# Retimed start-up and per-group schedule: later block write-back, casts issued ahead of the norm work, split down-code semaphore, moved mix, row, blend and next-group steps

A Trainium2 kernel in raw Bass, reviewed for correctness before it was run.

## The reference

~~~python
import numpy as np
import jax
import jax.numpy as jnp
def _softmax(x, axis=-1):
    return jax.nn.softmax(x, axis=axis)
def _gelu(x):
    return jax.nn.gelu(x, approximate=True)
def _silu(x):
    return jax.nn.silu(x)
def _sigmoid(x):
    return jax.nn.sigmoid(x)
def _layernorm(x, axis=-1, eps=1e-05):
    m = jnp.mean(x, axis=axis, keepdims=True)
    v = jnp.var(x, axis=axis, keepdims=True)
    return (x - m) / jnp.sqrt(v + eps)
def _scatter_add(tgt, idx, src, axis=0):
    return tgt.at[idx].add(src)
def _segment_sum(src, seg, n):
    return jax.ops.segment_sum(src, seg, n)
kernel_name = 'mk_recurrent_d1_jaxref_r4_18acc3'
def setup_inputs(seed: int=0):
    np.random.seed(seed)
    _w = jnp.asarray
    def _L0_attn_setup():
        import jax, jax.numpy as jnp
        import numpy as np
        B, T, V, D = (4, 512, 512, 128)
        key = jax.random.key(seed)
        ks = jax.random.split(key, 8)
        x = jax.random.normal(ks[0], (B, T, V), dtype=jnp.float32)
        Wq = 0.02 * jax.random.normal(ks[1], (V, D), dtype=jnp.float32)
        Wk = 0.02 * jax.random.normal(ks[2], (3, V, D), dtype=jnp.float32)
        Wv = 0.02 * jax.random.normal(ks[3], (3, V, D), dtype=jnp.float32)
        Wo = 0.02 * jax.random.normal(ks[4], (D, V), dtype=jnp.float32)
        Wg = 0.02 * jax.random.normal(ks[5], (V, 3), dtype=jnp.float32)
        decay_logits = jnp.array([0.0, 3.0, 5.0], dtype=jnp.float32)
        out_scale = jnp.float32(0.1)
        return {'x': x, 'Wq': Wq, 'Wk': Wk, 'Wv': Wv, 'Wo': Wo, 'Wg': Wg, 'decay_logits': decay_logits, 'out_scale': out_scale}
    _L0_attn_in = _L0_attn_setup()
    def _L0_ffn_setup():
        import jax, jax.numpy as jnp
        import numpy as np
        HIDDEN = 512
        INTER = 1376
        LUT_SIZE = 16
        def _ghost_linear(x, idx, lut):
            w = lut[idx]
            return jnp.einsum('bsh,oh->bso', x, w)
        key = jax.random.key(seed)
        k_x, k_lut, k_g, k_u, k_d = jax.random.split(key, 5)
        x = jax.random.normal(k_x, (2, 1024, HIDDEN), dtype=jnp.float32)
        lut = jax.random.normal(k_lut, (LUT_SIZE,), dtype=jnp.float32) * 0.02
        gate_idx = jax.random.randint(k_g, (INTER, HIDDEN), 0, LUT_SIZE, dtype=jnp.int32)
        up_idx = jax.random.randint(k_u, (INTER, HIDDEN), 0, LUT_SIZE, dtype=jnp.int32)
        down_idx = jax.random.randint(k_d, (HIDDEN, INTER), 0, LUT_SIZE, dtype=jnp.int32)
        return {'x': x, 'lut': lut, 'gate_idx': gate_idx, 'up_idx': up_idx, 'down_idx': down_idx}
    _L0_ffn_in = _L0_ffn_setup()
    _d = {'L0_attn_x': _L0_attn_in['x'], 'L0_attn_Wq': _L0_attn_in['Wq'], 'L0_attn_Wk': _L0_attn_in['Wk'], 'L0_attn_Wv': _L0_attn_in['Wv'], 'L0_attn_Wo': _L0_attn_in['Wo'], 'L0_attn_Wg': _L0_attn_in['Wg'], 'L0_attn_decay_logits': _L0_attn_in['decay_logits'], 'L0_attn_out_scale': _L0_attn_in['out_scale'], 'L0_ffn_lut': _L0_ffn_in['lut'], 'L0_ffn_gate_idx': _L0_ffn_in['gate_idx'], 'L0_ffn_up_idx': _L0_ffn_in['up_idx'], 'L0_ffn_down_idx': _L0_ffn_in['down_idx']}
    _x0 = _d['L0_attn_x']
    _d['L0_attn_x'] = jax.random.normal(jax.random.fold_in(jax.random.key(seed), 1), (8, 1024, 512), dtype=_x0.dtype)
    del _x0
    return _d
def reference(L0_attn_x, L0_attn_Wq, L0_attn_Wk, L0_attn_Wv, L0_attn_Wo, L0_attn_Wg, L0_attn_decay_logits, L0_attn_out_scale, L0_ffn_lut, L0_ffn_gate_idx, L0_ffn_up_idx, L0_ffn_down_idx):
    def _L0_attn_ref(x, Wq, Wk, Wv, Wo, Wg, decay_logits, out_scale):
        import jax, jax.numpy as jnp
        import numpy as np
        B, T, V, D = (4, 512, 512, 128)
        Tn = x.shape[1]
        q = x @ Wq
        gate = jax.nn.softmax(x @ Wg, axis=-1)
        pos = jnp.arange(Tn)
        diff = pos[None, :] - pos[:, None]
        causal = (diff > 0).astype(x.dtype)
        expn = jnp.maximum(diff - 1, 0).astype(x.dtype)
        blended = jnp.zeros(q.shape, dtype=x.dtype)
        for i in range(3):
            k = x @ Wk[i]
            v = x @ Wv[i]
            decay = jax.nn.sigmoid(decay_logits[i])
            w = decay ** expn * causal
            scores = jnp.einsum('btd,bsd->bts', q, k) * w[None]
            retrieved = jnp.einsum('bts,bsd->btd', scores, v)
            blended = blended + gate[..., i:i + 1] * retrieved
        return blended @ Wo * out_scale
    def _L0_ffn_ref(x, lut, gate_idx, up_idx, down_idx):
        import jax, jax.numpy as jnp
        import numpy as np
        HIDDEN = 512
        INTER = 1376
        LUT_SIZE = 16
        def _ghost_linear(x, idx, lut):
            w = lut[idx]
            return jnp.einsum('bsh,oh->bso', x, w)
        gate = _ghost_linear(x, gate_idx, lut)
        up = _ghost_linear(x, up_idx, lut)
        h = jax.nn.silu(gate) * up
        return _ghost_linear(h, down_idx, lut)
    x = L0_attn_x
    xn = _layernorm(x, axis=-1)
    s = _L0_attn_ref(xn, L0_attn_Wq, L0_attn_Wk, L0_attn_Wv, L0_attn_Wo, L0_attn_Wg, L0_attn_decay_logits, L0_attn_out_scale)
    g = _silu(_L0_ffn_ref(xn, L0_ffn_lut, L0_ffn_gate_idx, L0_ffn_up_idx, L0_ffn_down_idx))
    x = x + s * g
    return x
_drawn_inputs = setup_inputs
def setup_inputs(seed=0):
    import zlib
    import numpy as np
    out = dict(_drawn_inputs(seed))
    spreads = {}
    factors = {}
    for name, (base, spread) in spreads.items():
        noise = np.random.default_rng([zlib.crc32(name.encode()), seed]).standard_normal(out[name].shape)
        drawn = base * np.exp(spread * noise) if base else spread * noise
        out[name] = jnp.asarray(drawn.astype(out[name].dtype))
    for name, factor in factors.items():
        out[name] = (out[name] * factor).astype(out[name].dtype)
    return out
~~~

## The kernel before

This version passed the check below.

Parts that the change does not touch are left out, as marked.

~~~python
from contextlib import ExitStack
import concourse.bass as bass
from concourse import mybir
ALU = mybir.AluOpType
ACT = mybir.ActivationFunctionType
AX = mybir.AxisListType
F32 = mybir.dt.float32
F16 = mybir.dt.float16
I32 = mybir.dt.int32
RADD = bass.bass_isa.ReduceOp.add
P = 128
BANK = 512
GT = 4
GRP = GT * P
NLUT = 16
CG = 4
QR = P // CG
XP = 9
WP = 8
FP = 14
TP = 14
QP = -14
SP = -16
HP = -(5 + 2 * WP + XP)
def attention_ffn_kernel(nc, x, idx, lut, wq, wk, wv, wo, wg, decay_logits, out_scale, out):
    NTOK, V = x.shape
    D = wq.shape[1]
    NH = wk.shape[0]
    KC = V // P
    F = 1376
    FC = -(-F // P)
    FM = [min(P, F - m * P) for m in range(FC)]
    T = 1024
    NB = NTOK // T
    GPB = T // GRP
    assert GPB == 2 and KC == 4 and D == P and V == BANK and NH == 3
    NBLK = idx.shape[0]
    UNR = 3
    SLOTS = 6
    HALF = GRP // 2
    HV = V // 2
    NSET = -(-FC // 2)
    NP = 7
    NPG = NSET * NP
    MS = [[m for m in (2 * s, 2 * s + 1) if m < FC] for s in range(NSET)]
    MW = [P * len(ms) for ms in MS]
# ... lines 47 to 49 left out
    OP = [-QP, -QP, -QP - SP, XP]
    W_DOWN = 2 * KC * F
    assert NBLK * BANK >= W_DOWN + FC * V
    QKV = (1 + 2 * NH) * D + NH
    CK, CV, CGT = D, (1 + NH) * D, (1 + 2 * NH) * D
    HD = NH * D
    VB = [2, 3, 0, 1]
    TILES = [0, 2, 1, 3]
    DOWN = [3, 2, 1, 0]
    whole = W_DOWN // BANK + 1
    UNITS = [("down", b) for b in range(whole, whole + 7)]
    SETS = [5, 2, 3, 4, 1, 0]
    BASE = {}
    for s in SETS:
        if s == NSET - 1:
            BASE[s] = len(UNITS) - 1
            UNITS += [("last", 1), ("last", 0)]
        else:
            BASE[s] = len(UNITS)
            UNITS += [("quad", s, A21), ("quad", s, A22), ("quad", s, A11), ("quad", s, A12)]
    UNITS += [("down", b) for b in range(whole + 7, whole + 10)] + [("ends",)]
    NU = len(UNITS)
    EARLY = {s: n // 2 for n, s in enumerate(SETS)}
    def spans(c, col, w):
        found = []
        while w:
            n = min(w, BANK - col % BANK)
            found.append((c, col // BANK, col % BANK, n))
            c, col, w = c + n, col + n, w - n
        return found
    COLUMNS = {"ends": [(NU - 1, 0, W_DOWN, 2 * P), (NU - 1, 2 * P, (whole + 10) * BANK, 2 * P)]}
# ... lines 81 to 85 left out
    NCAST = {key: sum(len(spans(*cols[1:])) for cols in columns) for key, columns in COLUMNS.items()}
    SUM = {S1: (A21, 1, A22), S3: (A11, -1, A21), S2: (S1, -1, A11), S4: (A12, -1, S2)}
    SUMT = {T1: ("B12", "B11"), T3: ("B22", "B12"), T2: ("B22", T1), T4: ("B21", T2)}
    BANK_OF = {S1: 0, S2: 1, S3: 2, S4: 3}
    BANK_OFT = {T1: 0, T2: 1, T3: 2, T4: 3}
    PIECES = {}
    for s in SETS:
        for op, a, b in ((S4, 6, 7), (S1, 2, 3), (S3, 3, 4), (S2, 4, 5)):
            PIECES.setdefault(BASE[s] + a, []).append((s, op, 0))
            PIECES.setdefault(BASE[s] + b, []).append((s, op, 1))
    q = BASE[SETS[-2]]
    for op, a in ((T1, 4), (T3, 5), (T2, 6), (T4, 8)):
        PIECES.setdefault(q + a, []).append((None, op, 0))
        PIECES.setdefault(q + a + 1, []).append((None, op, 1))
    for p in PIECES.values():
        p.sort(key=lambda piece: -piece[2])
    ORDERED = [piece for u in range(NU) for piece in PIECES.get(u, ())]
    NTH = {piece: n for n, piece in enumerate(ORDERED)}
    BUSY = {}
    before = {}
    for n, (s, op, part) in enumerate(ORDERED):
        bank = (BANK_OFT if s is None else BANK_OF)[op]
        if part == 0:
            BUSY[s, op] = before.get(bank, 0)
        else:
            before[bank] = n + 1
    STORED, HELD = [], {}
    n = 0
    for u in UNITS:
        if u[0] == "last":
            n += 4
            for op in ((A11, A12), (A21, A22))[u[1]]:
                HELD[NSET - 1, op] = n
        else:
            n += 4 if u[0] == "ends" else 2
            if u[0] == "quad":
                HELD[u[1], u[2]] = n
        STORED.append(n)
    WRITES = {}
    for s in SETS:
        for op, u in ((A22, 1), (A11, 2), (A12, 3), (S1, 3), (S3, 4), (S2, 5), (S4, 7)):
            WRITES.setdefault(BASE[s] + u + SLOTS + 1, []).append((s, op))
    with ExitStack() as ctx:
        def sb(name, shape, dt):
            return ctx.enter_context(nc.sbuf_tensor(name, shape, dt))
        def ps(name, dt=F32):
            return ctx.enter_context(nc.psum_tensor(name, [P, BANK], dt))
        def sem(name):
            return ctx.enter_context(nc.semaphore(name))
        wd_hi = sb("wd_hi", [P, FC * V], F16)
        wd_lo = sb("wd_lo", [P, FC * V], F16)
        a_hi = sb("a_hi", [P, KC, QKV], F16)
        a_lo = sb("a_lo", [P, KC, QKV], F16)
        wo_hi = sb("wo_hi", [P, V], F16)
        wo_lo = sb("wo_lo", [P, V], F16)
        ring = sb("ring", [P, 2, NP, 2, BANK], F16)
        x_sb = sb("x_sb", [P, 2, GT, V], F32)
        xp = sb("xp", [P, 2, V], F32)
        xhat_half = sb("xhat_half", [P, GT, 2, V], F16)
        xt = sb("xt", [P, 2, 2 * KC, GRP], F16)
        xt_hi, xt_lo = xt[:, :, 0:KC], xt[:, :, KC:2 * KC]
        tt = sb("tt", [P, 4, HV], F32)
# ... lines 148 to 161 left out
        fade_rows = nc.dram_tensor("fade_rows", [NH, 2 * P], F32, kind="Internal")
        codes16 = nc.dram_tensor("codes16", [NU, QR, CG * BANK], F16, kind="Internal")
        blocks = nc.dram_tensor("blocks", [NSET, NP, P, 2, BANK], F16, kind="Internal")
# ... lines 165 to 170 left out
        fade_v = sb("fade_v", [P, NH], F32)
        nhalf = sb("nhalf", [P, GT], F32)
        WO, LUT = 4, 5
        amax = sb("amax", [P, 6], F32)
        gsum = sb("gsum", [P, 5], F32)
        ebits = sb("ebits", [P, 6], I32)
        up_e = sb("up_e", [P, 6], I32)
# ... lines 178 to 188 left out
        moments = sb("moments", [P, GT, 2], F32)
        var = sb("var", [P, GT], F32)
        rstd = sb("rstd", [P, GT], F32)
        logit = sb("logit", [P, GT, NH], F32)
        lmax = sb("lmax", [P, GT], F32)
# ... lines 194 to 214 left out
        HB = FC * GRP * 2
        sizes = dict(h_hi=HB, h_lo=HB, cb=5 * BANK * 4, qk=(1 + NH) * GRP * 4, v=GT * HD * 4, vb=GT * HD * 4,
                     kn=GT * HD * 4, ph=HD * 4, bl=GRP * 4, mp=2 * HD * 4)
        build = UNR * CG * CG * BANK * 2
        region = sb("region", [P, max(sum(sizes.values()), build + KC * QKV * 4) // 4], F32)
        at = {}
# ... lines 221 to 232 left out
        XC, YC, ZC, SC = (cb[:, 0], cb[:, 1]), cb[:, 2], cb[:, 3], cb[:, 4]
# ... lines 234 to 239 left out
        vb32 = xp[:, 0, 0:HD]
        n_oh = UNR * CG * CG * BANK // 2
        onehot = region[:, 0:n_oh].bitcast(F16).rearrange("p (u j q c) -> p u j q c", u=UNR, j=CG, q=CG)
        a32 = region[:, n_oh:n_oh + KC * QKV].rearrange("p (k c) -> p k c", k=KC)
        wo32 = q32
        a21 = tt[:, 0:2].rearrange("p c v -> p (c v)").bitcast(F16).rearrange("p (s c) -> p s c", s=2)
        n_ix = CG * BANK // 2
        spare = x_sb[:, 1].rearrange("p t v -> p (t v)")
        codes = [spare[:, n:n + n_ix].bitcast(F16).rearrange("p (q c) -> p q c", q=CG) for n in (0, n_ix)]
        for half in (xt[:, 1].rearrange("p k t -> p (k t)"), chalf[:, :, :, :].rearrange("p a s v -> p (a s v)")):
            codes += [half[:, n:n + CG * BANK].rearrange("p (q c) -> p q c", q=CG) for n in (0, CG * BANK)]
        assert len(codes) == SLOTS
        def landed(b):
            return 16 * (b // SLOTS + (b % SLOTS >= UNR))
        FB = [ps("F1"), ps("F2"), ps("F3"), ps("F4")]
        B = [ps("B0"), ps("B1"), ps("B2"), ps("B3")]
        LUHI = [FB[0], FB[1]]
        LULO = [FB[2], FB[3]]
        s_x = [sem("x_in0"), sem("x_in1")]
        s_y = [sem(f"y_out{t}") for t in range(GT)]
        s_first = [sem(f"first_codes{u}") for u in range(UNR)]
        s_idx = [sem(f"codes_in{u}") for u in range(SLOTS)]
        s_cast_down = sem("down_codes_cast")
        s_cast_set = {s: sem(f"set_codes_cast{s}") for s in SETS}
        s_cast_ends = sem("end_codes_cast")
        s_w = sem("qkv_in")
        s_wo = sem("wo_in")
        s_small = sem("lut_in")
        s_par = sem("parameters_in")
        s_const = sem("const_ready")
        s_eye = sem("signed_eyes_ready")
        s_cstep = sem("const_step")
        s_init = sem("init_step")
        s_sq = sem("squares_ready")
        s_gsum = sem("norms_ready")
        s_lscale = sem("lut_scales_ready")
        s_osc = sem("out_scale_step")
        s_scale = sem("scales_ready")
        s_dec = sem("decay_step")
        s_pow = sem("power_step")
        s_pick = sem("pick_ready")
        s_row = sem("fade_rows_written")
        s_mrow = sem("mask_rows_in")
# ... lines 283 to 294 left out
        s_mv = sem("moments_done")
        s_var = sem("var_done")
        s_rstd = sem("rstd_done")
        s_xh = sem("xhat_ready")
        s_xhi = sem("xhat_hi_ready")
# ... lines 300 to 341 left out
        s_h1 = sem("h1_ready")
        s_h2 = sem("h2_ready")
        s_hh1 = sem("h1_hi_ready")
        s_hh2 = sem("h2_hi_ready")
        s_hl1 = sem("h1_lo_ready")
        s_hl2 = sem("h2_lo_ready")
        s_pf = sem("ffn_in_psum")
        s_pso = sem("attn_in_psum")
        s_g = sem("g_ready")
        s_y1 = sem("product_ready")
        s_yr = sem("y_ready")
        x_v = x.rearrange("(n t p) v -> n p t v", t=GT, p=P)
        out_v = out.rearrange("(n t p) v -> n p t v", t=GT, p=P)
        f_up = scale_up[:, :].bitcast(F32)
        f_down = scale_down[:, :].bitcast(F32)
        f_hf = scale_hf[:, :].bitcast(F32)
        SCORES = {2: 0, 12: 1, 24: 2, 34: 3}
        RETRIEVE = {6: 0, 17: 1, 29: 2}
        PROBS = {3: 0, 13: 1, 25: 2}
        LOWPR = {4: 0, 14: 1, 26: 2}
        MIX = {9: 0, 20: 1, 30: 2}
        MIXSUM = {10: 0, 21: 1, 31: 2}
        UPDATE = {9: 0, 18: 1, 32: 2}
        ROWS1 = {11: 0, 23: 1, 33: 2}
        ROWS2 = {12: 0, 24: 1, 34: 2}
        BLEND = {16: 0, 28: 1, 38: 2}
        EXP, GATES = 0, 4
        XHAT = {10: 0, 16: 1, 26: 2, 27: 3}
        XLOW = {11: 0, 17: 1, 27: 2, 28: 3}
        XPOSE = {15: 0, 20: 1, 31: 2, 32: 3}
        XSUM = {17: 0, 28: 1}
        XSUMHI = {18: 0, 29: 1}
        XSUMLO = {19: 0, 31: 1}
        PARTS = ((0, CK), (CK, CV), (CV, CGT), (CGT, QKV))
        NSM = 6
        NMIX = 2 * NH
        NRS = 8
        NMS = 3
        NTT = 4
        MATS = [0, 1, 2, 3, WO]
        SQUARE_AT = {6: 0, 7: 1, 8: 2, 9: 3, 10: WO}
        HIGH_AT = {18: 0, 19: 1, 21: 2, 23: 3, 25: WO}
        LOW_AT = {20: 0, 21: 1, 23: 2, 25: 3, 27: WO}
        SCALES_AT = 16
        NORM_AT = 4
        XHAT_AT = {7: 0, 9: 1, 11: 2, 13: 3}
        XLOW_AT = {8: 0, 10: 1, 12: 2, 14: 3}
        WEIGHTS_AT = {4: 0, 5: 1, 6: 2, 7: 3}
        XPOSE_AT = {16: 0, 18: 1, 20: 2, 22: 3}
        FREE = 1
        def row_group(i, g):
            return i * GPB + (GPB - 1 - g)
        def width(s):
            return 2 * MW[s]
        def held(s, op, hl):
            if s is not None:
                return (a21 if op == A21 else ring[:, s % 2, op])[:, hl, 0:width(s)]
            if op in SUMT:
                return xtc[:, 8 * hl + 2 * op:8 * hl + 2 * op + 2, :]
            k, c = 2 * (op[1] == "2"), HALF * (op[2] == "2")
            return xt[:, 0, KC * hl + k:KC * hl + k + 2, c:c + HALF]
        block = ctx.enter_context(nc.Block())
        @block.sync
        def _(sp):
            for t in range(GT):
                sp.sem_inc(s_y[t], 16 * FREE)
            for par in range(2):
                for p in range(NP):
                    sp.sem_inc(s_ring[par][p], 16 * FREE)
# ... lines 411 to 419 left out
                if n == 0:
                    sp.dma_start(a32[:, :, 0:D], wq.rearrange("(c p) d -> p c d", p=P)).then_inc(s_w, 16)
                    sp.dma_start(a32[:, :, CGT:QKV], wg.rearrange("(c p) d -> p c d", p=P)).then_inc(s_w, 16)
                    sp.dma_start(wo32[:, :], wo).then_inc(s_wo, 16)
                else:
                    h = n - 1
                    sp.dma_start(a32[:, :, CK + h * D:CK + (h + 1) * D],
                                 wk[h].rearrange("(c p) d -> p c d", p=P)).then_inc(s_w, 16)
                    sp.dma_start(a32[:, :, CV + h * D:CV + (h + 1) * D],
                                 wv[h].rearrange("(c p) d -> p c d", p=P)).then_inc(s_w, 16)
            def transpose(dst, src, done):
                sp.sem_inc(s_go, 1)
                sp.dma_start_transpose(dst, src).then_inc(done, 16)
            def transpose_x(par, j, n):
                t = TILES[j]
                sp.wait_ge(s_xlo, n)
                transpose(xt[:, par, :, t * P:(t + 1) * P], xhat_half[:, t].rearrange("p s v -> p (s v)"), s_xt[t])
            def load_codes(b):
                u = UNITS[b]
                if u[0] == "down":
                    sp.wait_ge(s_cast_down, 16 * (1 + (b >= BASE[SETS[-1]])))
                elif u[0] == "ends":
                    sp.wait_ge(s_cast_ends, 16 * NCAST["ends"])
                else:
                    s = u[1] if u[0] == "quad" else NSET - 1
                    sp.wait_ge(s_cast_set[s], 16 * NCAST[s])
                if b >= SLOTS:
                    sp.wait_ge(s_oh, CG * (b - SLOTS + 1))
                rows = codes16[b].unsqueeze(1).broadcast_to([QR, CG, CG * BANK])
                sp.dma_start(codes[b % SLOTS].rearrange("p q c -> p (q c)"), rows).then_inc(s_idx[b % SLOTS], 16)
            def write_block(s, op):
                if (s, op) in HELD:
                    sp.wait_ge(s_wst, HELD[s, op])
                else:
                    sp.wait_ge(s_sum, NTH[s, op, 1] + 1)
                w = width(s)
                sp.dma_start(blocks[s, op][:, :, 0:w], ring[:, s % 2, op, :, 0:w]).then_inc(s_wr[s % 2][op], 16)
            for b in range(UNR, NU + SLOTS + 2):
                if b < NU:
                    load_codes(b)
                if b in WEIGHTS_AT:
                    load_weights(WEIGHTS_AT[b])
                if b in XPOSE_AT:
                    transpose_x(0, XPOSE_AT[b], XPOSE_AT[b] + 1)
                for s, op in WRITES.get(b, ()):
                    write_block(s, op)
            sp.wait_ge(s_oh, CG * NU)
            def load_block(s, op):
                w = width(s)
                sp.dma_start(ring[:, s % 2, op, :, 0:w], blocks[s, op][:, :, 0:w]).then_inc(s_ring[s % 2][op], 16)
            def group(i, g, last):
                gi = i * GPB + g
                if not last:
                    nxt = row_group(i + (g + 1) // GPB, (g + 1) % GPB)
                    for t in DOWN:
                        sp.wait_ge(s_y[t], 16 * (gi + FREE))
                        sp.sem_inc(s_go, 1)
                        sp.dma_start(x_sb[:, 1 - g, t], x_v[nxt][:, t]).then_inc(s_x[1 - g], 16)
                sp.wait_ge(s_qkl, gi * (1 + NH) + 1 + NH)
                for s, half in enumerate((qk_hi, qk_lo)):
                    transpose(k_nat[:, s], half[:, 1:].rearrange("p j t -> p (j t)"), s_kn)
                def blend(n):
                    t = DOWN[n]
                    sp.wait_ge(s_rs, (gi * GT + n + 2) * NRS)
                    transpose(blend_t[:, t], mixed_half[:, n % 2].rearrange("p s d -> p (s d)"), s_bl[t])
                for n in range(NPG):
                    s, op = n // NP, n % NP
                    if s + 2 < NSET or not last:
                        sp.wait_ge(s_pp, gi * NPG + n + 1)
                        load_block((s + 2) % NSET, op)
                    if n in XPOSE and not last:
                        transpose_x(1 - g, XPOSE[n], gi * GT + GT + XPOSE[n] + 1)
                    if n in BLEND:
                        blend(BLEND[n])
                if not last:
                    for pair in range(2):
                        sp.wait_ge(s_tl, gi * 2 + pair + 1)
                        transpose(xtc[:, :, pair * P:(pair + 1) * P], chalf[:, pair].rearrange("p s v -> p (s v)"),
                                  s_xtc)
                for d, t in enumerate(DOWN):
                    if d == 1:
                        blend(GT - 1)
                    sp.wait_ge(s_yr, gi * GT + d + 1 + FREE)
                    sp.sem_inc(s_go, 1)
                    sp.dma_start(out_v[row_group(i, g)][:, t], x_sb[:, g, t]).then_inc(s_y[t], 16)
            for par in range(2):
                for p in range(NP):
                    sp.wait_ge(s_wr[par][p], 16 * NSET // 2)
            with sp.Fori(0, NB - 1) as i:
                for g in range(GPB):
                    group(i, g, False)
            for g in range(GPB):
                group(NB - 1, g, g == GPB - 1)
            for t in range(GT):
                sp.wait_ge(s_y[t], 16 * (NB * GPB + FREE))
        @block.gpsimd
        def _(pool):
            G_ = nc.gpsimd
            pool.sem_inc(s_hl1, 2 * FREE)
            pool.sem_inc(s_hl2, 2 * FREE)
            pool.sem_inc(s_tt, 2 * NTT * FREE)
            pool.sem_inc(s_ms, NMS * FREE)
            for b in range(UNR):
                rows = idx[UNITS[b][1]].rearrange("p q c -> p (q c)").unsqueeze(1).broadcast_to([QR, CG, CG * BANK])
                pool.dma_start(codes[b].rearrange("p q c -> p (q c)"), rows).then_inc(s_first[b], 16)
            def cast(u, c, col, w, done):
                for c, b, at0, n in spans(c, col, w):
                    pool.dma_start(codes16[u].rearrange("r (q c) -> (r q) c", q=CG)[:, c:c + n],
                                   idx[b].rearrange("r q c -> (r q) c")[:, at0:at0 + n]).then_inc(done, 16)
            def cast_down(b0, b1):
                u0, n = UNITS.index(("down", b0)), b1 - b0
                pool.dma_start(codes16[u0:u0 + n].rearrange("b p c -> (b p) c"),
                               idx[b0:b1].rearrange("b p q c -> (b p) (q c)")).then_inc(s_cast_down, 16)
            cast_down(whole + 3, whole + 7)
            G_.iota(pidx[:, :], pattern=[[0, 1]], base=0, channel_multiplier=1).then_inc(s_const, 1)
            G_.memset(eye4, 0.0).then_inc(s_cstep, 1)
            G_.memset(flip[:, :], 0.0).then_inc(s_cstep, 1)
            G_.memset(nhalf[:, :], -0.5).then_inc(s_cstep, 1)
            G_.memset(fade_end, 0.0).then_inc(s_cstep, 1)
            G_.memset(plus[:, :], 0.0).then_inc(s_cstep, 1)
            G_.memset(minus[:, :], 0.0).then_inc(s_cstep, 1)
            pool.wait_ge(s_cstep, 6)
            G_.affine_select(out=eye4, in_=eye4, compare_op=ALU.not_equal, fill=1.0, base=0,
                             pattern=[[-1, CG], [-CG, QR]], channel_multiplier=1).then_inc(s_const, 1)
            G_.affine_select(out=flip[:, :], in_=flip[:, :], compare_op=ALU.not_equal, fill=1.0,
                             base=-(P - 1), pattern=[[1, P]], channel_multiplier=1).then_inc(s_const, 1)
            for m, one in ((plus, 1.0), (minus, -1.0)):
                G_.affine_select(out=m[:, :], in_=m[:, :], compare_op=ALU.not_equal, fill=one, base=0,
                                 pattern=[[-1, P]], channel_multiplier=1).then_inc(s_eye, 1)
            def cast_set(s):
                for u, c, col, w in COLUMNS[s]:
                    cast(u, c, col, w, s_cast_set[s])
            cast_set(SETS[0])
            cast_set(SETS[1])
            pool.wait_ge(s_var, 2)
            G_.tensor_tensor(rstd[:, :], var[:, :], nhalf[:, :], ALU.pow).then_inc(s_rstd, 1)
            cast_set(SETS[2])
            cast_set(SETS[3])
            pool.wait_ge(s_sq, 5)
            G_.partition_all_reduce(gsum[:, :], amax[:, 0:5], P, RADD).then_inc(s_gsum, 1)
            cast_set(SETS[4])
            cast_set(SETS[5])
            cast_down(whole + 7, whole + 10)
            for u, c, col, w in COLUMNS["ends"]:
                cast(u, c, col, w, s_cast_ends)
            G_.iota(fade_s[:, :], pattern=[[0, NH]], base=0, channel_multiplier=1,
                    allow_small_or_imprecise_dtypes=True).then_inc(s_cstep, 1)
            G_.iota(fade_t[:, :], pattern=[[0, NH]], base=P - 1, channel_multiplier=-1,
                    allow_small_or_imprecise_dtypes=True).then_inc(s_cstep, 1)
            G_.memset(fade_tile[:, :], float(P)).then_inc(s_cstep, 1)
            pool.wait_ge(s_dec, 3)
            pool.wait_ge(s_cstep, 9)
            for m in (fade_t, fade_s, fade_tile):
                G_.tensor_tensor(m[:, :], decay[:, :], m[:, :], ALU.pow).then_inc(s_pow, 1)
            with nc.allow_non_contiguous_dma(reason="384 values, once"):
                pool.dma_start(fade_rows[:, P:2 * P], fade_end).then_inc(s_row, 16)
                pool.wait_ge(s_pow, 1)
                pool.dma_start(fade_rows[:, 0:P].rearrange("h t -> t h"), fade_t[:, :]).then_inc(s_row, 16)
                pool.wait_ge(s_row, 32)
                pool.dma_start(mask_up[:, :, :], bass.AP(fade_rows, 1, [[1, P], [2 * P, NH], [1, P]])).then_inc(s_mrow, 16)
            def heads(ap):
                return ap.rearrange("p (h c) -> p h c", h=NH)
            def group(i, g, last):
                gi = i * GPB + g
                if not last:
                    pool.wait_ge(s_var, 2 * gi + 4)
                    G_.tensor_tensor(rstd[:, :], var[:, :], nhalf[:, :], ALU.pow).then_inc(s_rstd, 1)
                def low1(s):
                    c, M, w = gi * NSET + s + 1, FM[MS[s][0]], len(MS[s])
# ... lines 589 to 636 left out
                for n in range(NPG):
# ... lines 638 to 642 left out
                    if n in LOWPR:
                        low_probs(LOWPR[n])
                    if n in MIXSUM:
                        mix_sum(MIXSUM[n])
                    if n in XLOW and not last:
                        x_low(XLOW[n])
                    if n in XSUM and not last:
                        x_sums(XSUM[n])
                    if n in XSUMLO and not last:
                        x_sums_low(XSUMLO[n])
                low1(NSET - 1)
                low2(NSET - 1)
# ... lines 655 to 662 left out
        def _(act):
# ... lines 664 to 672 left out
            def square(n):
                if n == 0:
                    act.wait_ge(s_w, 16 * (2 + 2 * NH))
                if n == WO:
                    act.wait_ge(s_wo, 16)
                    src, dst = wo32[:, :], wo_hi[:, :]
                else:
                    src, dst = a32[:, :, slice(*PARTS[n])], a_hi[:, :, slice(*PARTS[n])]
                nc.scalar.activation(dst, src, ACT.Square, accum_out=amax[:, n:n + 1]).then_inc(s_sq, 1)
            def high(n):
                if n == 0:
                    act.wait_ge(s_scale, 2)
                if n == WO:
                    src, dst = wo32[:, :], wo_hi[:, :]
                else:
                    src, dst = a32[:, :, slice(*PARTS[n])], a_hi[:, :, slice(*PARTS[n])]
                copy(dst, src, scale=f_up[:, n:n + 1]).then_inc(s_ahi, 1)
            def store(b):
# ... lines 691 to 700 left out
                else:
# ... lines 702 to 704 left out
                    for n, op in enumerate(ops):
                        if op == A21:
                            if s != SETS[0]:
                                prev = SETS[SETS.index(s) - 1]
                                act.wait_ge(s_psum, NTH[prev, S3, 0] + 1)
                        elif EARLY[s]:
# ... lines 711 to 713 left out
            def store_sum(s, op, part):
# ... lines 715 to 717 left out
                else:
                    if part == 0 and EARLY[s]:
                        act.wait_ge(s_wr[s % 2][op], 16 * EARLY[s])
                    copy(held(s, op, part), B[BANK_OF[op]][:, 0:width(s)]).then_inc(s_sum, 1)
            for b in range(NU):
                store(b)
                if b in XHAT_AT:
                    x_high(XHAT_AT[b], XHAT_AT[b] + 1)
                for piece in PIECES.get(b, ()):
                    store_sum(*piece)
                if b in SQUARE_AT:
                    square(SQUARE_AT[b])
                if b in HIGH_AT:
                    high(HIGH_AT[b])
            act.wait_ge(s_pmask, 1)
            copy(mask[:, :, :].rearrange("p h t -> p (h t)"), B[3][:, 0:HD], scale=2.0 ** SP).then_inc(s_mask, 1)
            def group(i, g, last):
# ... lines 735 to 788 left out
                for n in range(NPG):
# ... lines 790 to 803 left out
                    if n in PROBS:
                        high_probs(PROBS[n])
                    if n in MIX:
                        mix(MIX[n])
                    if n in XHAT and not last:
                        x_high(XHAT[n], gi * GT + GT + XHAT[n] + 1)
                    if n in XSUMHI and not last:
                        act.wait_ge(s_tt, (gi * 2 + 3 + XSUMHI[n]) * NTT)
                        copy(chalf[:, XSUMHI[n], 0], tt[:, :, :].rearrange("p c v -> p (c v)")).then_inc(s_th, 1)
                high1(NSET - 1)
                high2(NSET - 1)
# ... lines 815 to 829 left out
        def _(dve):
            V_ = nc.vector
# ... lines 832 to 839 left out
            def norm(par, loads, gi):
                def aggregate(t):
                    V_.bn_aggr(moments[:, t], stats[:, t]).then_inc(s_mv, 1)
                def variance(a, b):
                    V_.tensor_scalar(var[:, a:b], moments[:, a:b, 1], 1e-5, 2.0 ** (-2 * XP), ALU.add,
                                     ALU.mult).then_inc(s_var, 1)
                n0 = gi * GT
                dve.wait_ge(s_x[par], loads)
# ... lines 848 to 860 left out
            def xhat_tile(par, gi, j):
                t = TILES[j]
                if j == 0:
                    dve.wait_ge(s_rstd, gi + 1)
                V_.tensor_scalar(xp[:, j % 2], x_sb[:, par, t], moments[:, t, 0:1], rstd[:, t:t + 1],
                                 ALU.subtract, ALU.mult).then_inc(s_xh, 1)
            def x_low(j, n):
# ... lines 868 to 870 left out
            def compare(b):
                u = b % UNR
                if b < UNR:
                    dve.wait_ge(s_first[u], 16)
                else:
                    dve.wait_ge(s_idx[b % SLOTS], landed(b))
                    dve.wait_ge(s_lu, b - UNR + 1)
                for j in range(CG):
                    V_.tensor_scalar(onehot[:, u, j], codes[b % SLOTS], code[:, j:j + 1], None,
                                     ALU.is_equal).then_inc(s_oh, 1)
            def low_part(n, order):
                dve.wait_ge(s_ahi, order + 1)
                if n == WO:
                    src, dst, hi = wo32[:, :], wo_lo[:, :], wo_hi[:, :]
                else:
# ... lines 886 to 914 left out
            step(V_.tensor_reduce(lutcol[:, :], lutpick[:, :, :], AX.X, ALU.add))
            step(V_.tensor_reduce(amax[:, LUT:LUT + 1], lutrow[:, :], AX.X, ALU.max, apply_absolute_value=True))
            exponents(amax[:, LUT:LUT + 1], slice(LUT, LUT + 1), 90.0, 165.0)
            shifted(scale_up[:, LUT:LUT + 1], up_e[:, LUT:LUT + 1], s_lscale)
            dve.wait_ge(s_lscale, 1)
# ... lines 920 to 923 left out
            for j in range(CG):
                V_.tensor_scalar(pick_hi[:, j], eye[:, :], lut_hi32[:, j:j + 1], None, ALU.mult).then_inc(s_pick, 1)
                V_.tensor_scalar(pick_lo[:, j], eye[:, :], lut_lo32[:, j:j + 1], None, ALU.mult).then_inc(s_pick, 1)
            for b in range(NU):
                compare(b)
                if b == 0:
# ... lines 930 to 932 left out
                    V_.reciprocal(decay[:, :], decay[:, :]).then_inc(s_dec, 1)
                if b == NORM_AT:
                    norm(0, 16 * GT, 0)
                if b == 2:
# ... lines 937 to 942 left out
                    shifted(scale_hf[:, :], hf_e[:, :], s_lscale)
                if b in XLOW_AT:
                    x_low(XLOW_AT[b], XLOW_AT[b] + 1)
                if b in XHAT_AT:
                    j = XHAT_AT[b]
                    if j >= 2:
                        dve.wait_ge(s_xlo, j - 1)
                    xhat_tile(0, 0, j)
                if b == SCALES_AT:
                    dve.wait_ge(s_gsum, 1)
                    exponents(gsum[:, :], slice(0, LUT), 40.0, 200.0)
                    shifted(scale_up[:, 0:LUT], up_e[:, 0:LUT], s_scale)
                    down_exponents(slice(0, LUT), FP)
                    shifted(scale_down[:, 0:LUT], down_e[:, 0:LUT], s_scale)
                if b in LOW_AT:
                    low_part(LOW_AT[b], MATS.index(LOW_AT[b]))
            V_.memset(state[:, :], 0.0).then_inc(s_st, 1)
            dve.wait_ge(s_lscale, 3)
            dve.wait_ge(s_par, 32)
            for m, n in enumerate((0, 1, 2, WO)):
                V_.tensor_scalar(oscale[:, :], oscale[:, :], f_down[:, n:n + 1], 2.0 ** OP[m], ALU.mult,
                                 ALU.mult).then_inc(s_osc, 1)
# ... lines 965 to 980 left out
            def softmax_out(gi):
# ... lines 982 to 989 left out
                V_.tensor_tensor(gate_t[:, :, :], gate[:, :, :],
                                 fade_q[:, :].unsqueeze(1).broadcast_to([P, GT, NH]), ALU.mult).then_inc(s_sm, 1)
            def rows1(gi, n):
                c0 = (gi * GT + n + 1) * NRS
                dve.wait_ge(s_ms, (gi * GT + n + 2) * NMS)
# ... lines 995 to 1003 left out
                V_.tensor_scalar(row_down[:, :], row_e[:, :], 2.0 ** 23, -TP * 2.0 ** 23, ALU.mult,
                                 ALU.add).then_inc(s_rs, 1)
            def rows2(gi, n):
                t = DOWN[n]
                c0 = (gi * GT + n + 1) * NRS
# ... lines 1009 to 1032 left out
            def group(i, g, last):
# ... lines 1034 to 1102 left out
                for n in range(NPG):
# ... lines 1104 to 1119 left out
                    if n in PROBS:
                        probs_masked(gi, PROBS[n])
                    if n in UPDATE:
                        update_state(i, g, UPDATE[n])
                    if n in ROWS1:
                        rows1(gi, ROWS1[n])
                    if n in ROWS2:
                        rows2(gi, ROWS2[n])
                    if n in XHAT and not last:
                        j = XHAT[n]
                        if j == 0:
                            dve.wait_ge(s_vbl, gi * GT + GT)
                        elif j == 2:
                            dve.wait_ge(s_tt, (gi * 2 + 3) * NTT)
                            dve.wait_ge(s_xlo, gi * GT + GT + 2)
                        xhat_tile(1 - g, gi + 1, j)
                c21(NSET - 1)
                h1(NSET - 1)
                h2(NSET - 1)
                probs_masked(gi, GT - 1)
                for d, t in enumerate(DOWN):
                    if d == 1:
                        update_state(i, g, GT - 1)
                        rows1(gi, GT - 1)
                        rows2(gi, GT - 1)
                    dve.wait_ge(s_g, gi * GT + d + 1 + FREE)
                    dve.wait_ge(s_pso, gi * GT + d + 1)
                    V_.scalar_tensor_tensor(out=g_sb[:, d % 2], in0=FB[(1, 2)[d % 2]][:, :], scalar=row_out[:, t:t + 1],
                                            in1=g_sb[:, d % 2], op0=ALU.mult, op1=ALU.mult).then_inc(s_y1, 1)
                    dve.wait_ge(s_y1, gi * GT + d + 1 + FREE)
                    V_.tensor_tensor(x_sb[:, g, t], g_sb[:, d % 2], x_sb[:, g, t], ALU.add).then_inc(s_yr, 1)
            dve.wait_ge(s_mask, 1)
            with dve.Fori(0, NB - 1) as i:
                for g in range(GPB):
                    group(i, g, False)
            for g in range(GPB):
                group(NB - 1, g, g == GPB - 1)
        @block.tensor
        def _(pe):
            T_ = nc.tensor
            def look_up(b):
                if b >= 2:
                    pe.wait_ge(s_wst, STORED[b - 2])
                u = b % UNR
                for j in range(CG):
                    pe.wait_ge(s_oh, b * CG + j + 1)
# ... lines 1166 to 1199 left out
            pe.wait_ge(s_eye, 2)
            for b in range(NU):
                look_up(b)
                for s, op, part in PIECES.get(b, ()):
# ... lines 1204 to 1252 left out
            def group(i, g, last):
# ... lines 1254 to 1272 left out
                def product(s, p):
# ... lines 1274 to 1300 left out
                    for n, m in enumerate(MS[s]):
                        M = FM[m]
# ... lines 1303 to 1320 left out
                for d, t in enumerate(DOWN):
# ... lines 1322 to 1330 left out
                    for k in range(FC):
                        K = FM[k]
# ... lines 1333 to 1362 left out
def kernel(**inputs):
# ... lines 1364 to 1367 left out
    B, T, V = a["attn_x"].shape
    F = a["ffn_gate_idx"].shape[0]
# ... lines 1370 to 1372 left out
    parts = [w.T.reshape(V // 128, 128, F).transpose(1, 0, 2).reshape(128, -1)
             for w in (a["ffn_gate_idx"], a["ffn_up_idx"])]
    parts.append(down.reshape(chunks, 128, V).transpose(1, 0, 2).reshape(128, -1))
    cols = sum(p.shape[1] for p in parts)
    blocks = -(-cols // 512)
    blocks += -blocks % 3
    idx = np.zeros((128, blocks * 512), down.dtype)
    idx[:, :cols] = np.concatenate(parts, 1)
    idx = idx.reshape(4, 32, blocks, 512).transpose(2, 1, 0, 3)
    arrays = {
        "x": a["attn_x"].reshape(B * T, V), "idx": idx, "lut": a["ffn_lut"],
        "wq": a["attn_Wq"], "wk": a["attn_Wk"], "wv": a["attn_Wv"], "wo": a["attn_Wo"], "wg": a["attn_Wg"],
        "decay_logits": a["attn_decay_logits"], "out_scale": a["attn_out_scale"].reshape(1),
# ... lines 1386 to 1388 left out
    args = [nc.dram_tensor(f"in_{k}", v.shape, mybir.dt.from_np(v.dtype), kind="ExternalInput").ap()
            for k, v in arrays.items()]
    out = nc.dram_tensor("out_y", (B * T, V), F32, kind="ExternalOutput").ap()
# ... lines 1392 to 1395 left out
~~~

## The change

The change removes stalls by moving work to places where its inputs are already available. In the start-up, the sync engine issues the ring write-backs `LAG = 3` units behind instead of one. The pool engine queues every code cast before it waits for the variance and the squares, and the norm, transposes and weight splits move later to match. In the steady loop the mix, row-scale, blend and next-group x steps are spread over other product slots, and the third tile's row work and blend move past the product loop. The down-code casts get one semaphore per transfer because both can now be in flight together.

~~~diff
--- before.py
+++ after.py
@@ -120,12 +120,13 @@
             n += 4 if u[0] == "ends" else 2
             if u[0] == "quad":
                 HELD[u[1], u[2]] = n
         STORED.append(n)
+    LAG = 3
     WRITES = {}
     for s in SETS:
         for op, u in ((A22, 1), (A11, 2), (A12, 3), (S1, 3), (S3, 4), (S2, 5), (S4, 7)):
-            WRITES.setdefault(BASE[s] + u + SLOTS + 1, []).append((s, op))
+            WRITES.setdefault(BASE[s] + u + SLOTS + LAG, []).append((s, op))
     with ExitStack() as ctx:
         def sb(name, shape, dt):
             return ctx.enter_context(nc.sbuf_tensor(name, shape, dt))
         def ps(name, dt=F32):
@@ -258,9 +259,9 @@
         s_x = [sem("x_in0"), sem("x_in1")]
         s_y = [sem(f"y_out{t}") for t in range(GT)]
         s_first = [sem(f"first_codes{u}") for u in range(UNR)]
         s_idx = [sem(f"codes_in{u}") for u in range(SLOTS)]
-        s_cast_down = sem("down_codes_cast")
+        s_cast_down = [sem(f"down_codes_cast{n}") for n in range(2)]
         s_cast_set = {s: sem(f"set_codes_cast{s}") for s in SETS}
         s_cast_ends = sem("end_codes_cast")
         s_w = sem("qkv_in")
         s_wo = sem("wo_in")
@@ -358,37 +359,37 @@
         SCORES = {2: 0, 12: 1, 24: 2, 34: 3}
         RETRIEVE = {6: 0, 17: 1, 29: 2}
         PROBS = {3: 0, 13: 1, 25: 2}
         LOWPR = {4: 0, 14: 1, 26: 2}
-        MIX = {9: 0, 20: 1, 30: 2}
-        MIXSUM = {10: 0, 21: 1, 31: 2}
-        UPDATE = {9: 0, 18: 1, 32: 2}
-        ROWS1 = {11: 0, 23: 1, 33: 2}
-        ROWS2 = {12: 0, 24: 1, 34: 2}
-        BLEND = {16: 0, 28: 1, 38: 2}
+        MIX = {11: 0, 18: 1, 32: 2}
+        MIXSUM = {12: 0, 20: 1, 34: 2}
+        UPDATE = {9: 0, 18: 1, 30: 2}
+        ROWS1 = {16: 0, 24: 1}
+        ROWS2 = {17: 0, 25: 1}
+        BLEND = {20: 0, 28: 1}
         EXP, GATES = 0, 4
-        XHAT = {10: 0, 16: 1, 26: 2, 27: 3}
-        XLOW = {11: 0, 17: 1, 27: 2, 28: 3}
-        XPOSE = {15: 0, 20: 1, 31: 2, 32: 3}
-        XSUM = {17: 0, 28: 1}
-        XSUMHI = {18: 0, 29: 1}
-        XSUMLO = {19: 0, 31: 1}
+        XHAT = {10: 0, 12: 1, 26: 2, 27: 3}
+        XLOW = {11: 0, 13: 1, 27: 2, 28: 3}
+        XPOSE = {15: 0, 17: 1, 31: 2, 32: 3}
+        XSUM = {16: 0, 29: 1}
+        XSUMHI = {20: 0, 33: 1}
+        XSUMLO = {22: 0, 36: 1}
         PARTS = ((0, CK), (CK, CV), (CV, CGT), (CGT, QKV))
         NSM = 6
         NMIX = 2 * NH
         NRS = 8
         NMS = 3
         NTT = 4
         MATS = [0, 1, 2, 3, WO]
         SQUARE_AT = {6: 0, 7: 1, 8: 2, 9: 3, 10: WO}
-        HIGH_AT = {18: 0, 19: 1, 21: 2, 23: 3, 25: WO}
-        LOW_AT = {20: 0, 21: 1, 23: 2, 25: 3, 27: WO}
-        SCALES_AT = 16
-        NORM_AT = 4
-        XHAT_AT = {7: 0, 9: 1, 11: 2, 13: 3}
-        XLOW_AT = {8: 0, 10: 1, 12: 2, 14: 3}
+        HIGH_AT = {20: 0, 21: 1, 23: 2, 25: 3, 27: WO}
+        LOW_AT = {22: 0, 23: 1, 25: 2, 27: 3, 29: WO}
+        SCALES_AT = 18
+        NORM_AT = 6
+        XHAT_AT = {13: 0, 14: 1, 16: 2, 17: 3}
+        XLOW_AT = {14: 0, 15: 1, 17: 2, 18: 3}
         WEIGHTS_AT = {4: 0, 5: 1, 6: 2, 7: 3}
-        XPOSE_AT = {16: 0, 18: 1, 20: 2, 22: 3}
+        XPOSE_AT = {22: 0, 23: 1, 25: 2, 26: 3}
         FREE = 1
         def row_group(i, g):
             return i * GPB + (GPB - 1 - g)
         def width(s):
@@ -436,9 +437,9 @@
                 transpose(xt[:, par, :, t * P:(t + 1) * P], xhat_half[:, t].rearrange("p s v -> p (s v)"), s_xt[t])
             def load_codes(b):
                 u = UNITS[b]
                 if u[0] == "down":
-                    sp.wait_ge(s_cast_down, 16 * (1 + (b >= BASE[SETS[-1]])))
+                    sp.wait_ge(s_cast_down[b >= BASE[SETS[-1]]], 16)
                 elif u[0] == "ends":
                     sp.wait_ge(s_cast_ends, 16 * NCAST["ends"])
                 else:
                     s = u[1] if u[0] == "quad" else NSET - 1
@@ -453,9 +454,9 @@
                 else:
                     sp.wait_ge(s_sum, NTH[s, op, 1] + 1)
                 w = width(s)
                 sp.dma_start(blocks[s, op][:, :, 0:w], ring[:, s % 2, op, :, 0:w]).then_inc(s_wr[s % 2][op], 16)
-            for b in range(UNR, NU + SLOTS + 2):
+            for b in range(UNR, NU + SLOTS + LAG + 1):
                 if b < NU:
                     load_codes(b)
                 if b in WEIGHTS_AT:
                     load_weights(WEIGHTS_AT[b])
@@ -496,10 +497,10 @@
                         sp.wait_ge(s_tl, gi * 2 + pair + 1)
                         transpose(xtc[:, :, pair * P:(pair + 1) * P], chalf[:, pair].rearrange("p s v -> p (s v)"),
                                   s_xtc)
                 for d, t in enumerate(DOWN):
-                    if d == 1:
-                        blend(GT - 1)
+                    if d < 2:
+                        blend(GT - 2 + d)
                     sp.wait_ge(s_yr, gi * GT + d + 1 + FREE)
                     sp.sem_inc(s_go, 1)
                     sp.dma_start(out_v[row_group(i, g)][:, t], x_sb[:, g, t]).then_inc(s_y[t], 16)
             for par in range(2):
@@ -528,9 +529,9 @@
                                    idx[b].rearrange("r q c -> (r q) c")[:, at0:at0 + n]).then_inc(done, 16)
             def cast_down(b0, b1):
                 u0, n = UNITS.index(("down", b0)), b1 - b0
                 pool.dma_start(codes16[u0:u0 + n].rearrange("b p c -> (b p) c"),
-                               idx[b0:b1].rearrange("b p q c -> (b p) (q c)")).then_inc(s_cast_down, 16)
+                               idx[b0:b1].rearrange("b p q c -> (b p) (q c)")).then_inc(s_cast_down[b0 > whole + 3], 16)
             cast_down(whole + 3, whole + 7)
             G_.iota(pidx[:, :], pattern=[[0, 1]], base=0, channel_multiplier=1).then_inc(s_const, 1)
             G_.memset(eye4, 0.0).then_inc(s_cstep, 1)
             G_.memset(flip[:, :], 0.0).then_inc(s_cstep, 1)
@@ -550,19 +551,19 @@
                 for u, c, col, w in COLUMNS[s]:
                     cast(u, c, col, w, s_cast_set[s])
             cast_set(SETS[0])
             cast_set(SETS[1])
-            pool.wait_ge(s_var, 2)
-            G_.tensor_tensor(rstd[:, :], var[:, :], nhalf[:, :], ALU.pow).then_inc(s_rstd, 1)
             cast_set(SETS[2])
             cast_set(SETS[3])
-            pool.wait_ge(s_sq, 5)
-            G_.partition_all_reduce(gsum[:, :], amax[:, 0:5], P, RADD).then_inc(s_gsum, 1)
             cast_set(SETS[4])
             cast_set(SETS[5])
             cast_down(whole + 7, whole + 10)
             for u, c, col, w in COLUMNS["ends"]:
                 cast(u, c, col, w, s_cast_ends)
+            pool.wait_ge(s_var, 2)
+            G_.tensor_tensor(rstd[:, :], var[:, :], nhalf[:, :], ALU.pow).then_inc(s_rstd, 1)
+            pool.wait_ge(s_sq, 5)
+            G_.partition_all_reduce(gsum[:, :], amax[:, 0:5], P, RADD).then_inc(s_gsum, 1)
             G_.iota(fade_s[:, :], pattern=[[0, NH]], base=0, channel_multiplier=1,
                     allow_small_or_imprecise_dtypes=True).then_inc(s_cstep, 1)
             G_.iota(fade_t[:, :], pattern=[[0, NH]], base=P - 1, channel_multiplier=-1,
                     allow_small_or_imprecise_dtypes=True).then_inc(s_cstep, 1)
@@ -1136,8 +1137,10 @@
                 c21(NSET - 1)
                 h1(NSET - 1)
                 h2(NSET - 1)
                 probs_masked(gi, GT - 1)
+                rows1(gi, GT - 2)
+                rows2(gi, GT - 2)
                 for d, t in enumerate(DOWN):
                     if d == 1:
                         update_state(i, g, GT - 1)
                         rows1(gi, GT - 1)
~~~

## The check

The check is the build for the chip, then a run in the instruction-level simulator with its race detector on. The run must end, and the outputs must be finite and agree with the reference within bounds. The ways it can end:

A. it passes
B. a data race: two accesses to the same memory (SBUF, PSUM or DRAM) that nothing orders, a PSUM bank conflict among them
C. a semaphore race: a wait that different increments can meet, or an increment or clear that is not ordered with a wait and can change what the wait sees
D. deadlock or hang: instructions wait on each other for ever, whether the build finds the cycle, the simulator stops, or the run times out
E. NaN or inf turns up in an output or on the way
F. wrong values: finite, but they differ from the reference by more than the check allows
G. a read of memory that was never written or still holds another tile's data, or an access out of bounds
H. the build refuses the kernel: no space, an operand or instruction that the hardware rules do not allow, or a check of the builder such as low-precision accumulation
I. the chip stops the program with an error

## The review, before the run

Numbers used: F = 1376, FC = 11, NSET = 6, whole = 22, NU = 33. The bases are 5:6, 2:9, 3:13, 4:17, 1:21, 0:25.

**Down-code semaphore.** The second `cast_down` used to follow `pool.wait_ge(s_sq, 5)`, so SP had already passed its wait for 16. That ordering is gone, and a shared semaphore would let either transfer satisfy the wait. The split closes this. `b0 > whole + 3` selects 0 for units 3..6 and 1 for units 29..31. `b >= BASE[SETS[-1]]` (25) selects the same on the SP side. Each semaphore gets one DMA of 16. The set and end casts already wait for their full totals.

**LAG and the ring.** The last write key is 25+7+6+3 = 41, and the range ends at 42. ACT still waits for `s_wr` at 16·EARLY before it reuses a slot, so the risk is a cycle.
- Set 3's A22 at ACT unit 14 needs SP trip 16, which needs compare 10.
- Set 3's S4 at ACT 19 needs SP trip 22, which needs compare 16 and `s_xlo` 1 (DVE 14).
- Set 4's S4 at ACT 23 needs trip 25: compare 19 and `s_xlo` 3 (DVE 17).
- Set 1's S4 at ACT 27 needs trip 29: compare 23 and the second down cast.
- Set 0's S4 at ACT 31 needs trip 33, which has no code load.

All of these lie behind the waiting unit. The closing `16 * NSET // 2` = 48 still matches three writes per slot.

**Start-up norm and weights.** Pool's casts wait for nothing, so `rstd` needs only DVE 6 and `gsum` only ACT 10.
- `x_low` at DVE 14, 15, 17, 18 needs ACT 13, 14, 16, 17. Those need SP trips up to 19, hence compare 13 at most.
- `xhat_tile` 2 and 3 wait for `s_xlo` 1 and 2, already issued on DVE.
- Scales at 18 precede `high` at 20. `low_part` at 22, 23, 25, 27, 29 trails ACT 20, 21, 23, 25, 27.
- The T1 piece at PE 25 needs transposes from SP trips up to 26, which need compare 20.
- `wo32` is last read at DVE 29. Compares 30..32 still order that before the PE group work that leads to `q32` being rewritten.

**Steady group.** Producers stay ahead:
- RETRIEVE 6/17/29, MIX 11/18/32, MIXSUM 12/20/34.
- ROWS 16/24, then after the loop; BLEND 20/28, then d = 0 and d = 1.
- XHAT 10/12, XLOW 11/13, XPOSE 15/17, XSUM 16, HI 20, LO 22.
- The second pair runs 26/27 through 36, before SP's `s_tl` waits.

Blend 2 now follows the `xtc` transposes and precedes the d = 0 `s_yr` wait. DVE runs `rows2(gi, GT - 2)` before its d = 0 work, so there is no cycle. DOWN[2] is consumed only at d = 2.

**Changed relative order.** `probs_masked(n+1)` now runs before `rows1(n)` for n = 0 and n = 2. Its scores come from PE after RETRIEVE n (12 > 6, 24 > 17, 34 > 29). PE can reach them only once the earlier probabilities have been split, so that order does not depend on the row work.

**xp.** Tile j = 1 writes `xp[:, 1]` at 12 with no wait of its own. The j = 0 wait on `s_rstd` follows all of Pool's previous-group reads. Tiles 2 and 3 are covered by `s_tt` and `s_xlo`.

**Other buffers.** `xt[:, 1 - g]` was last read by PE in the group before, and SP's `s_pp` waits follow that. `tt` passes through `s_th`. `s_rs` is still incremented in tile order, 8 per tile. Arithmetic, shapes and dtypes are untouched.

**Least trust.** The bodies of `mix`, `mix_sum`, `rows2` and `update_state` are not shown. Reuse of `mp`, `mixed_half` and the attention PSUM banks might have been ordered only by the old positions. The pre-credited `s_ms` and the size of `bl` (four tiles) point to explicit reuse protection. RETRIEVE still falls well after the previous MIX.

Chances: A 83, B 6, C 3, D 4, E 0.5, F 1.5, G 1, H 0.5, I 0.5.

Forecast: A

## The result

The version passed the check. It also gave the right result on a Trainium2 chip.

## An earlier try

An earlier version of this change failed with a semaphore race:

~~~text
SemaphoreRace: Pool (I-1203) increments semaphore 115:down_codes_cast from 16 to 32 and is not ordered after SP (I-79)'s wait for it >= 16, which can be met by Pool (I-1115) (incremented it to 16) and also by this update: on hardware the wait may pass after either.
~~~

From that version to this one:

~~~diff
--- before.py
+++ after.py
@@ -254,19 +254,19 @@
             return 16 * (b // SLOTS + (b % SLOTS >= UNR))
         FB = [ps("F1"), ps("F2"), ps("F3"), ps("F4")]
         B = [ps("B0"), ps("B1"), ps("B2"), ps("B3")]
         LUHI = [FB[0], FB[1]]
         LULO = [FB[2], FB[3]]
         s_x = [sem("x_in0"), sem("x_in1")]
         s_y = [sem(f"y_out{t}") for t in range(GT)]
         s_first = [sem(f"first_codes{u}") for u in range(UNR)]
         s_idx = [sem(f"codes_in{u}") for u in range(SLOTS)]
-        s_cast_down = sem("down_codes_cast")
+        s_cast_down = [sem(f"down_codes_cast{n}") for n in range(2)]
         s_cast_set = {s: sem(f"set_codes_cast{s}") for s in SETS}
         s_cast_ends = sem("end_codes_cast")
         s_w = sem("qkv_in")
         s_wo = sem("wo_in")
         s_small = sem("lut_in")
         s_par = sem("parameters_in")
         s_const = sem("const_ready")
         s_eye = sem("signed_eyes_ready")
         s_cstep = sem("const_step")
@@ -432,19 +432,19 @@
                 sp.sem_inc(s_go, 1)
                 sp.dma_start_transpose(dst, src).then_inc(done, 16)
             def transpose_x(par, j, n):
                 t = TILES[j]
                 sp.wait_ge(s_xlo, n)
                 transpose(xt[:, par, :, t * P:(t + 1) * P], xhat_half[:, t].rearrange("p s v -> p (s v)"), s_xt[t])
             def load_codes(b):
                 u = UNITS[b]
                 if u[0] == "down":
-                    sp.wait_ge(s_cast_down, 16 * (1 + (b >= BASE[SETS[-1]])))
+                    sp.wait_ge(s_cast_down[b >= BASE[SETS[-1]]], 16)
                 elif u[0] == "ends":
                     sp.wait_ge(s_cast_ends, 16 * NCAST["ends"])
                 else:
                     s = u[1] if u[0] == "quad" else NSET - 1
                     sp.wait_ge(s_cast_set[s], 16 * NCAST[s])
                 if b >= SLOTS:
                     sp.wait_ge(s_oh, CG * (b - SLOTS + 1))
                 rows = codes16[b].unsqueeze(1).broadcast_to([QR, CG, CG * BANK])
                 sp.dma_start(codes[b % SLOTS].rearrange("p q c -> p (q c)"), rows).then_inc(s_idx[b % SLOTS], 16)
@@ -524,19 +524,19 @@
                 rows = idx[UNITS[b][1]].rearrange("p q c -> p (q c)").unsqueeze(1).broadcast_to([QR, CG, CG * BANK])
                 pool.dma_start(codes[b].rearrange("p q c -> p (q c)"), rows).then_inc(s_first[b], 16)
             def cast(u, c, col, w, done):
                 for c, b, at0, n in spans(c, col, w):
                     pool.dma_start(codes16[u].rearrange("r (q c) -> (r q) c", q=CG)[:, c:c + n],
                                    idx[b].rearrange("r q c -> (r q) c")[:, at0:at0 + n]).then_inc(done, 16)
             def cast_down(b0, b1):
                 u0, n = UNITS.index(("down", b0)), b1 - b0
                 pool.dma_start(codes16[u0:u0 + n].rearrange("b p c -> (b p) c"),
-                               idx[b0:b1].rearrange("b p q c -> (b p) (q c)")).then_inc(s_cast_down, 16)
+                               idx[b0:b1].rearrange("b p q c -> (b p) (q c)")).then_inc(s_cast_down[b0 > whole + 3], 16)
             cast_down(whole + 3, whole + 7)
             G_.iota(pidx[:, :], pattern=[[0, 1]], base=0, channel_multiplier=1).then_inc(s_const, 1)
             G_.memset(eye4, 0.0).then_inc(s_cstep, 1)
             G_.memset(flip[:, :], 0.0).then_inc(s_cstep, 1)
             G_.memset(nhalf[:, :], -0.5).then_inc(s_cstep, 1)
             G_.memset(fade_end, 0.0).then_inc(s_cstep, 1)
             G_.memset(plus[:, :], 0.0).then_inc(s_cstep, 1)
             G_.memset(minus[:, :], 0.0).then_inc(s_cstep, 1)
             pool.wait_ge(s_cstep, 6)
~~~

## Which parts matter

Each of these was run through the same check:

- the change without its part at lines 565 to 1140 (from `G_.iota(fade_s[:, :], pattern=[[0, NH]], base=0, channel_multiplier=1,`) of the kernel before: deadlocked ("DeadlockException: Deadlock detected! / simulate(): machine quiescent with 46 timeline(s) still parked — deadlock: /   core 0 I-10131: parked on DeviceAcquire { device: Engine { engine: Pool, component: WAIT_STAGE }, role: OTHER, parts: DeviceParts { mask: 65535, mode: 0 } }")

## Why

**Down-code casts.** The earlier try decides this place. It moved the casts but kept one `down_codes_cast` semaphore. The tool reported that SP's wait for 16 "can be met by Pool (I-1115) (incremented it to 16) and also by this update".

In the kernel before, the order came indirectly.
- Pool reached the second `cast_down` only after `pool.wait_ge(s_sq, 5)`.
- The first square waits for `16 * (2 + 2 * NH)` = 128 on `s_w`. The last of those eight loads is issued in SP trip 7.
- SP loads units 3 to 6 in trips 3 to 6, so all its waits for 16 had passed by then.

With the squares wait moved after the casts, no wait left on Pool between the two transfers orders the second after SP's waits. The cure is one semaphore each. `s_cast_down[b0 > whole + 3]` picks 0 for the first cast and 1 for the second. `s_cast_down[b >= BASE[SETS[-1]]]` picks 0 for units 3 to 6 and 1 for units 29 to 31. Each semaphore receives one 16.

**Late write-back.** ACT may not refill a ring slot until `act.wait_ge(s_wr[s % 2][op], 16 * EARLY[s])` is met. For set 3, base 13, A22 is stored at ACT unit 14. The write it needs is set 5's, at SP trip 6+1+6+3 = 16.

That trip first waits for compare 10. Compare 10 waits for PE unit 7, and PE 7 waits for ACT's store of unit 5. This lies well before the waiting unit. The S4 writes at trips 22, 25, 29 and 33 leave similar room.

The last key is 25+7+6+3 = 41. `range(UNR, NU + SLOTS + LAG + 1)` runs through 42 and reaches it. The old bound ended at 40, so it would have dropped set 0's S4. SP's closing wait for 48 could then not be met. That slip was not run.

**Moved Pool work and third tile.** One run left out the part from `G_.iota(fade_s` to line 1140 and deadlocked. That part holds both the re-inserted `rstd` and `gsum` lines on Pool and the added `rows1(gi, GT - 2)` and `rows2(gi, GT - 2)`. Their old copies stay deleted.

The printed code accounts for a deadlock already in start-up. DVE stands in its unit loop at unit 13, in `dve.wait_ge(s_rstd, gi + 1)` with `gi` 0. The only `pow` left that increments `s_rstd` is in Pool's group. There it follows `pool.wait_ge(s_var, 2 * gi + 4)`, a wait for 4, while start-up needed only 2. The two further increments can only come from DVE after its unit loop. So DVE waits for Pool, and Pool for a later DVE step. The tool names a parked Pool instruction but no line, so matching it to that wait is a reading.

In the passing version Pool's casts carry no waits. Its `rstd` needs DVE's unit 6 and its `gsum` needs ACT's unit 10. Both come before DVE uses them, at 13 and 18.

**Group tail.** DVE runs the third tile's rows after the product loop and before its `d` loop. SP runs `blend(GT - 2 + d)` at `d` 0 before its `s_yr` wait. So the blend depends on nothing behind that wait. Dropping only these two row calls was not run. The `s_rs` counts would then be eight short for the third blend.

**Not settled.** No run isolates `LAG`, the individual slot tables, or the row calls alone. The bodies of `mix`, `mix_sum` and `update_state` are left out, so the reuse of their buffers rests on the passing run.

## On a chip

This version also gave the right result on a Trainium2 chip, so what stays open is other timings. The skill page "DMA: Bandwidth & Descriptors" says that up to 16 engines finish a transfer independently and that two transfers in flight on one semaphore can meet a wait early. The split in the code removes that for the down casts, and nothing shown covers repeated chip runs.

## The review in hindsight

The forecast was right. The deciding step was: "The second `cast_down` used to follow `pool.wait_ge(s_sq, 5)`, so SP had already passed its wait for 16. That ordering is gone, and a shared semaphore would let either transfer satisfy the wait." This is what the earlier try's SemaphoreRace reports. The review then checked both index expressions of the split against the unit numbers.

The ring check was also sound. It placed set 3's A22 and four S4 reuses on ACT against the SP trips that free them, and the trips that load codes against the compares they wait for. It checked the last key, 41, against the new range.

The review named the unshown bodies as the place of least trust, which is fair, as the pages above do not close it. No real flaw stands out.

## What to carry to other kernels

When a wait is moved past DMA issues, look for semaphores whose several increments were kept apart only by that wait. If a partial count on such a semaphore can now be met by either transfer, give each transfer its own semaphore. When work moves between a table slot and explicit calls, or to a later place in the same stream, check that both halves of the move are there: the run without the re-inserted lines deadlocked.
